# A change to a kernel

A Trainium2 kernel in Tile. Each change is traced through the code before it is run; then its result is given, and at the end why.

## The inputs

The reference program's inputs, by name, type and shape:

~~~text
x: float32 [4, 384, 32, 32]
L0_conv_x_proj_weight: float32 [4, 44, 384]
L0_conv_dt_projs_weight: float32 [4, 384, 12]
L0_conv_dt_projs_bias: float32 [4, 384]
L0_conv_A_logs: float32 [1536, 16]
L0_conv_Ds: float32 [1536]
L0_conv_ln_weight: float32 [384]
L0_conv_ln_bias: float32 [384]
L0_ffn_gate_w: float32 [384, 4]
L0_ffn_gate_b: float32 [4]
L0_ffn_w1: float32 [4, 384, 1536]
L0_ffn_b1: float32 [4, 1536]
L0_ffn_w2: float32 [4, 1536, 384]
L0_ffn_b2: float32 [4, 384]
L1_conv_w_qkv: float32 [512, 384]
L1_conv_w_out: float32 [384, 512]
L1_conv_b_out: float32 [384]
L1_ffn_c_fc_1: float32 [1536, 32]
L1_ffn_c_fc_2: float32 [1, 12]
L1_ffn_c_proj_1: float32 [32, 1536]
L1_ffn_c_proj_2: float32 [12, 1]
~~~

## The kernel

This version passes the check below. Parts that the changes do not touch are left out, as marked.

~~~python
from contextlib import ExitStack, nullcontext
import numpy as np
import concourse.bass as bass
import concourse.tile as tile
from concourse import mybir
from concourse.masks import make_identity
F32 = mybir.dt.float32
I32 = mybir.dt.int32
AF = mybir.ActivationFunctionType
ALU = mybir.AluOpType
AX = mybir.AxisListType
PSUM = bass.MemoryType.PSUM
DRAM = bass.MemoryType.DRAM
P = 128
B = 4
D = 384
DC = D // P
HW = 32
L = HW * HW
HF = 512
NH = L // HF
KG = 4
ORDER = (0, 1, 3, 2)
NS = 16
R = 12
XD = R + 2 * NS
XA = P // 2
XP = XA + XD
NE = 4
TOP = 2
HID = 1536
FC = HID // P
SLOT = 256
NROW = (TOP * L // P + NE - 1) * P
NFULL = TOP * L // SLOT
NHALF = (NROW - NFULL * SLOT) // P
NSLOT = NFULL + NHALF
HEADS = 8
HD = 64
LIMIT = 1e30
INNER = HEADS * HD
MB = L // P
DB = 32
NB = D // DB
NJ = P // DB
NG = NS // NJ
KR = 32
KJ = D // KR
_COLS = [
# ... lines 50 to 58 left out
COL = {}
# ... lines 60 to 63 left out
NCOL = _at
NARROW = {"kw": 8, "k12": 2, "k4": 5, "got": 1, "bb": 2}
WIDE = {"kw": 10, "k12": 3, "k4": 4, "got": 2, "bb": 2}
EXACT = {"kw": 4, "k12": 2, "k4": 4, "got": 2}
FORWARD = 20000
NARROW_BANKS = {"o": 1, "p": 3}
WIDE_BANKS = {"o": 2, "p": 6}
class Room:
    def __init__(self, tc, ctx, name, bufs):
        self.tc, self.name, self.bufs = tc, name, bufs
        self.sb = ctx.enter_context(tc.tile_pool(name=name, bufs=1, reuse_waits="tile"))
    def open_banks(self, ctx, banks):
        self.banks = banks
        self.ps = ctx.enter_context(
            self.tc.tile_pool(name=self.name + "_ps", bufs=1, space=PSUM, reuse_waits="tile")
        )
    def tile(self, shape, tag, name):
        return self.sb.tile(shape, F32, tag=tag, name=name, bufs=self.bufs.get(tag, 1))
    def bank(self, tag, name):
        return self.ps.tile([P, HF], F32, tag=tag, name=name, bufs=self.banks[tag])
def halves(i):
    return slice(i * HF, (i + 1) * HF)
class Body:
    def __init__(self, ctx, tc, a):
        self.tc, self.nc, self.a = tc, tc.nc, a
        nc = self.nc
        const = ctx.enter_context(tc.tile_pool(name="const", bufs=1))
        self.const = const
        nc.scalar.preload_act_table_set("natural_log_exp_and_others")
        self.cols = const.tile([P, NCOL], F32, tag="cols", name="cols")
        nc.scalar.dma_start(out=self.cols, in_=a["cols"])
        self.ident = const.tile([P, P], F32, tag="ident", name="ident")
        make_identity(nc, self.ident)
        self.ones = const.tile([P, P], F32, tag="ones", name="ones")
        nc.gpsimd.memset(self.ones, 1.0)
        self.eps5 = const.tile([P, 1], F32, tag="eps5", name="eps5")
        nc.gpsimd.memset(self.eps5, 1e-5)
        self.eps6 = const.tile([P, 1], F32, tag="eps6", name="eps6")
        nc.gpsimd.memset(self.eps6, 1e-6)
        self.minus1 = const.tile([P, 1], F32, tag="minus1", name="minus1")
        nc.gpsimd.memset(self.minus1, -1.0)
        self.c2mean = const.tile([P, 1], F32, tag="c2mean", name="c2mean")
# ... lines 106 to 108 left out
    def exp_again(self, ins):
        with self.tc.issue_after(ins), self.tc.high_priority():
            self.nc.scalar.preload_act_table_set("natural_log_exp_and_others")
    def inverse_root(self, out, var, eps, scale=1.0):
        self.nc.scalar.activation(out, var, AF.Ln, bias=eps, scale=scale)
        self.nc.scalar.activation(out, out, AF.Exp, scale=-0.5)
    def col(self, name, i):
        at = COL[name][0] + i
        return self.cols[:, at : at + 1]
    def layernorm(self, src, dst, eps, psum, work, parts=range(NH)):
        nc = self.nc
        for i in parts:
            sl = halves(i)
            mean = psum.tile([P, HF], F32, tag="ps", name="ln_mean")
# ... lines 123 to 129 left out
            for c in range(DC):
                sq = work.tile([P, HF], F32, tag="k2", name="ln_sq", bufs=6)
                nc.scalar.activation(sq, dst[:, c, sl], AF.Square)
                sqs.append(sq)
            var = psum.tile([P, HF], F32, tag="ps", name="ln_var")
# ... lines 135 to 139 left out
    def scan_layer(self, x1, between):
        nc, tc, a = self.nc, self.tc, self.a
        with ExitStack() as ctx:
            wp = ctx.enter_context(tc.tile_pool(name="s_w", bufs=1))
            work = ctx.enter_context(tc.tile_pool(name="s_work", bufs=1))
            dram = ctx.enter_context(tc.tile_pool(name="s_dram", bufs=3, space=DRAM))
            dap = ctx.enter_context(tc.tile_pool(name="s_da", bufs=2, space=PSUM))
            psum = ctx.enter_context(tc.tile_pool(name="s_ps", bufs=2, space=PSUM))
            wx = wp.tile([P, DC, KG // 2, XP], F32, tag="wx", name="wx")
            nc.scalar.dma_start(out=wx, in_=a["wx"].rearrange("(c p) k m -> p c k m", p=P))
            nega = wp.tile([P, KG * NB * NG], F32, tag="nega", name="nega")
# ... lines 151 to 153 left out
            dsum = wp.tile([P, DC], F32, tag="dsum", name="dsum")
# ... lines 155 to 158 left out
            sel = wp.tile([P, DB], F32, tag="sel", name="sel")
# ... lines 160 to 162 left out
            def start(b):
                x = work.tile([P, DC, L], F32, tag="u", name="u")
                src = a["x"][b].rearrange("(c p) l -> p c l", p=P)
                if b > 0:
                    nc.sync.dma_start(out=x, in_=src)
                    self.layernorm(x, x, self.eps6, psum, work)
                    return x
                for i in range(NH):
                    nc.sync.dma_start(out=x[:, :, halves(i)], in_=src[:, :, halves(i)])
                self.layernorm(x, x, self.eps6, psum, work, parts=[0])
                return x
            def finish(b, y, i):
                self.layernorm(y, y, self.eps5, psum, work, parts=[i])
                for c in range(DC):
# ... lines 177 to 181 left out
                    x = work.tile([P, HF], F32, tag="k2", name="x", bufs=6)
# ... lines 183 to 201 left out
            for n, unit in enumerate(units):
# ... lines 203 to 205 left out
                if n + 1 < len(units):
# ... lines 207 to 209 left out
                    project = self.project(units[n + 1], us[nb], wx, work, dram, psum, ahead)
                    next(project)
                if n % NH == 0:
                    carry = wp.tile([P, NB * NG], F32, tag=f"carry{n // NH % 2}", name="carry")
                if k == 0 and i == 0:
                    y = work.tile([P, DC, L], F32, tag="y", name="y")
                for c in range(DC):
                    acc = psum.tile([P, HF], F32, tag="ps", name="acc")
                    for _ in self.chunk(
                        unit, n % NH == 0, c, fed, carry, nega, sel, acc, work, dap
                    ):
                        next(project, None)
                    if k % 2 == 0:
                        ys = y[:, c, halves(i)]
                        out = acc
                    else:
                        w = slice(i * (HW // NH), (i + 1) * (HW // NH))
                        ys = y[:, c, :].rearrange("p (h w) -> p h w", h=HW)[:, :, w]
                        out = acc.rearrange("p (w h) -> p h w", h=HW)
                    if k == 0:
                        nc.vector.scalar_tensor_tensor(
                            ys, us[b][:, c, halves(i)], dsum[:, c : c + 1], out, op0=ALU.mult, op1=ALU.add
                        )
                    else:
                        nc.vector.tensor_add(ys, ys, out)
                if k == ORDER[-1]:
                    self.under_way.setdefault(b, fed[2])
                    finish(b, y, i)
                    if n + 1 == len(units) or units[n + 1][0] != b:
                        between(b)
    def project(self, unit, u, wx, work, dram, psum, made):
        nc, a = self.nc, self.a
# ... lines 242 to 244 left out
        def rows_of(c):
            if by_cols:
                return u[:, c, :].rearrange("p (h w) -> p h w", h=HW)[:, :, w]
            return u[:, c, halves(i)]
        def to_rows(ap):
            return ap.rearrange("p (w h) -> p h w", h=HW) if by_cols else ap
        def part(c):
            if by_cols:
                return u[:, c, :].rearrange("p (h w) -> p w h", h=HW)[:, w, :]
            return u[:, c, halves(i)]
        def split(ap):
            return ap.rearrange("p (w h) -> p w h", h=HW) if by_cols else ap
        def k2(name, shape=(P, HF)):
            return work.tile([*shape], F32, tag="k2", name=name, bufs=6)
# ... lines 259 to 261 left out
        if k < KG // 2:
            ps = psum.tile([P, HF], F32, tag="ps", name="xd_ps")
# ... lines 264 to 269 left out
            both = dram.tile([XP, HF], F32, tag=f"both{k}{i}", name="both")
            nc.sync.dma_start(out=both, in_=xd)
            self.kept[k, i] = both
        else:
            both = self.kept[k - KG // 2, i]
            nc.sync.dma_start(out=xd, in_=both)
# ... lines 276 to 279 left out
        for g in range(NG):
            bc = work.tile([P, 2, HF], F32, tag="bcs", name="bcs", bufs=5)
# ... lines 282 to 286 left out
        dd = dram.tile([2, D, HF], F32, tag="dd", name="dd")
        made += [bcs, dd]
        yield
        def begin(c):
            ps = psum.tile([P, HF], F32, tag="ps", name="dt_ps")
            nc.tensor.matmul(ps, wdt[:, c * P : (c + 1) * P], xd, start=True, stop=True)
            bias = self.col("dtb", k * DC + c)
            mag, one_e, lnw = k2("mag"), k2("one_e"), k2("lnw")
            relu = k2("relu") if b == 0 else ps
            nc.scalar.activation(mag, ps, AF.Abs, bias=bias)
            nc.scalar.activation(relu, ps, AF.Relu, bias=bias)
# ... lines 298 to 300 left out
            if b == 0:
                nc.scalar.activation(one_e, one_e, AF.Identity, bias=1.0, scale=-1.0)
                terms = [lnw, one_e, mag, relu]
                for t in terms:
                    nc.tensor.matmul(
                        ps, self.ident, t, start=(t is terms[0]), stop=(t is terms[-1])
                    )
            else:
                nc.scalar.activation(one_e, one_e, AF.Identity, bias=self.minus1)
            return ps, mag, one_e, lnw
        def behind(engine):
            if self.place_behind is None:
                return nullcontext()
            return self.tc.issue_after(self.place_behind[engine])
        for c in range(DC):
            ps, mag, one_e, lnw = begin(c)
            yield
            if b > 0:
                with behind("pool"):
                    nc.gpsimd.tensor_sub(mag, one_e, mag)
                    nc.gpsimd.tensor_sub(lnw, lnw, mag)
            yield
            d, du = mag, one_e
            rows = slice(c * P, (c + 1) * P)
            with behind("dve"):
                if b > 0:
                    nc.vector.tensor_add(ps, ps, lnw)
# ... lines 328 to 332 left out
    def chunk(self, unit, first, c, fed, carry, nega, sel, acc, work, dap):
# ... lines 334 to 337 left out
        for q in range(NJ // 2):
            pair = []
            at = c * P + q * 2 * DB
            for s in range(2):
                t = work.tile([P, 2, HF], F32, tag="dtr", name="dtr", bufs=7)
# ... lines 343 to 349 left out
        def run(ap):
            return ap[:, ::-1] if k >= 2 else ap
        last = 0 if k >= 2 else HF - 1
        for g in range(NG):
            bc = bcs[g]
            out = []
            for q in range(NJ // 2):
                bx = work.tile([P, 2, HF], F32, tag="bx", name="bx", bufs=6)
# ... lines 358 to 362 left out
                for j in range(2):
                    block = c * NJ + 2 * q + j
                    col = (k * NB + block) * NG + g
                    da = dap.tile([P, HF], F32, tag="da", name="da")
# ... lines 367 to 369 left out
                    hold = carry[:, at + j : at + j + 1]
                    h = bx[:, j, :] if q == 0 else da
                    nc.vector.tensor_tensor_scan(
                        run(h), run(da), run(bx[:, j, :]), 0.0 if first else hold,
                        ALU.mult, ALU.add,
                    )
                    if q == 1:
                        if first:
                            nc.vector.tensor_copy(hold, h[:, last : last + 1])
                        dve = nc.vector.tensor_mul(bx[:, j, :], h, cg).ins
                if q == 0:
                    if first:
                        for j in range(2):
                            nc.vector.tensor_copy(
# ... lines 384 to 396 left out
            self.place_behind = {"pool": pool, "dve": dve}
            yield
    def open_tail(self, ctx):
        nc, tc, a = self.nc, self.tc, self.a
        self.dram = ctx.enter_context(tc.tile_pool(name="t_dram", bufs=1, space=DRAM))
        self.x2 = [
            self.dram.tile([L, D], F32, tag=f"x2_{b}", name=f"x2_{b}") for b in range(B)
        ]
        self.sums = self.const.tile(
            [P, B, HEADS // 2, MB * 2, NH], F32, tag="sums", name="sums"
        )
        return Room(tc, ctx, "t", NARROW)
    def tail_batch(self, b, x1, room):
        if b == 0:
            self.moe_consts(room)
            self.route(b, x1, room)
        xc = self.first_layer(b, room)
        self.second_layer(b, xc, room, lambda: b + 2 < B and self.route(b + 1, x1, room))
    def first_layer(self, b, room):
        self.experts(b, self.slots, room)
        with self.tc.high_priority(offset=FORWARD):
            xt, xn = self.combine(b, *self.place, room)
            return self.prologue(xt, xn, room)
    def second_layer(self, b, xc, room, between):
        att = self.attention(xc, self.sums[:, b], room)
        between()
        with self.tc.high_priority(offset=FORWARD):
            self.last_layers(b, att, room)
    def overflow(self, room):
        nc = self.nc
        flag = self.const.tile([1, 1], I32, tag="flag", name="flag")
        top = room.tile([P, 1], "top", "top")
        nc.vector.tensor_reduce(
            top, self.sums.rearrange("p b t m i -> p (b t m i)"), AX.X, ALU.max
        )
        ps = room.bank("p", "top_ps")
        nc.tensor.matmul(ps[:1, :P], top, self.ident, start=True, stop=True)
        nc.vector.tensor_reduce(top[:1, :], ps[:1, :P], AX.X, ALU.max)
        nc.vector.tensor_scalar(flag, top[:1, :], LIMIT, None, op0=ALU.is_gt)
        return flag
    def tokens(self, b):
        return self.x2[b].rearrange("(m p) d -> p m d", p=P)
    def stats(self, xt, eps, room):
        nc = self.nc
        st = room.tile([P, MB, 6], "st", "st")
        mv = room.tile([P, MB, 2], "mv", "mv")
        rstd = room.tile([P, MB], "rstd", "rstd")
        for m in range(MB):
            nc.vector.bn_stats(st[:, m, :], xt[:, m, :])
            nc.vector.bn_aggr(mv[:, m, :], st[:, m, :])
        self.inverse_root(rstd, mv[:, :, 1], eps)
        return mv[:, :, 0], rstd
    def less_mean(self, mean, rstd, room, tag):
        less = room.tile([P, MB], tag, "less")
        ps = room.bank("p", "less_ps")[:, :MB]
        self.nc.scalar.copy(ps, rstd)
        self.nc.vector.scalar_tensor_tensor(less, mean, -1.0, ps, op0=ALU.mult, op1=ALU.mult)
        return less
    def moe_consts(self, room):
        nc, a, wp = self.nc, self.a, self.const
        turn = wp.tile([P, DC, P + NE], F32, tag="turn", name="turn")
        wg = turn[:, :, P:]
        nc.sync.dma_start(out=wg, in_=a["wg"].rearrange("(c p) e -> p c e", p=P))
        for c in range(DC):
            nc.vector.tensor_copy(turn[:, c, :P], self.ident)
        ps = room.bank("p", "wg_ps")
        for c in range(DC):
            nc.tensor.matmul(ps[:, :NE], self.ones, wg[:, c, :], start=(c == 0), stop=(c == DC - 1))
        for c in range(DC):
            nc.vector.scalar_tensor_tensor(
                wg[:, c, :], ps[:, :NE], -1.0 / D, wg[:, c, :], op0=ALU.mult, op1=ALU.add
            )
        self.turn = turn
        bg = wp.tile([P, NE], F32, tag="bg", name="bg")
        nc.sync.dma_start(out=bg, in_=a["bg"].partition_broadcast(P))
        self.bg = bg
        def count(name, shape, pattern, base=0, channel=0):
            i = wp.tile([P, *shape], I32, tag=name, name=name + "_i")
            nc.gpsimd.iota(i, pattern=pattern, base=base, channel_multiplier=channel)
            f = i.bitcast(F32)
            nc.vector.tensor_copy(f, i)
            return f
        before = count("before", [P], [[1, P]], channel=-1)
        nc.vector.tensor_scalar(before, before, 0.0, None, op0=ALU.is_gt)
        self.before = before
        lower = count("lower", [NE, NE], [[1, NE], [-1, NE]])
        nc.vector.tensor_scalar(lower, lower, 0.0, None, op0=ALU.is_gt)
        self.lower = lower
        self.full = count("full", [L // P], [[P, L // P]])
        self.slot_at = count("slot_at", [NSLOT], [[1, NSLOT]])
        size = NROW
        self.zero = wp.tile([P, P], F32, tag="zero", name="zero")
        nc.gpsimd.memset(self.zero, 0.0)
        self.rows, self.made = [], []
        for b in range(B):
            self.rows.append(self.dram.tile([size, D], F32, tag=f"rows{b}", name=f"rows{b}"))
            self.made.append(self.dram.tile([size, D], F32, tag=f"made{b}", name=f"made{b}"))
    def clear(self, b):
        nc = self.nc
        self.zeroed = []
        for at in range(0, NROW, P):
            ins = nc.sync.dma_start(
                out=self.rows[b][at : at + P, :].rearrange("p (c d) -> p c d", c=DC),
                in_=self.zero.unsqueeze(1).to_broadcast([P, DC, P]),
            ).ins
            self.depend(ins, self.under_way[b])
            self.zeroed.append(ins)
    def depend(self, later, earlier):
        self.tc.add_manual_dep(
            later, earlier.name,
            mybir.DependencyInfo(mybir.DependencyClass.Sync, mybir.DependencyReason.DATA),
            reason="order",
        )
    def route(self, b, x1, room):
        self.clear(b)
        with self.tc.high_priority(offset=FORWARD):
            self.place, self.slots = self.spread(b, x1, room)
    def spread(self, b, x1, room):
        nc = self.nc
        src = x1[b].rearrange("(c p) l -> p c l", p=P)
        st = room.tile([P, MB, 6], "r_st", "st")
        mv = room.tile([P, MB, 2], "r_mv", "mv")
        rstd = room.tile([P, MB], "r_rstd", "rstd")
        sc = room.tile([P, MB, NE], "sc", "sc")
        def evict(ps, xt, sc):
            ps = ps[:, :, : DC * (P + NE)].rearrange("p o (c e) -> p o c e", c=DC)
            nc.scalar.copy(xt.rearrange("p o (c e) -> p o c e", c=DC), ps[:, :, :, :P])
            nc.vector.tensor_reduce(
                sc, ps[:, :, :, P:].rearrange("p o c e -> p o e c"), AX.X, ALU.add
            )
        for m in [*range(MB // 2, MB, 2), *range(0, MB // 2, 2)]:
            x = room.tile([P, DC, 2 * P], "k4", "x")
            nc.sync.dma_start(out=x, in_=src[:, :, m * P : (m + 2) * P])
            xt = room.tile([P, 2, D], "k4", "xt")
            for o in range(2):
                ps = room.bank("p", "tt_ps")
                cols = slice(o * P, (o + 1) * P)
                for c in range(DC):
                    nc.tensor.matmul(
                        ps[:, c * (P + NE) : (c + 1) * (P + NE)], x[:, c, cols], self.turn[:, c, :],
                        start=True, stop=True,
                    )
                evict(ps.unsqueeze(1), xt[:, o : o + 1, :], sc[:, m + o : m + o + 1, :])
            for o in range(2):
                nc.vector.bn_stats(st[:, m + o, :], xt[:, o, :])
                nc.vector.bn_aggr(mv[:, m + o, :], st[:, m + o, :])
            nc.sync.dma_start(out=self.tokens(b)[:, m : m + 2, :], in_=xt)
        self.inverse_root(rstd, mv[:, :, 1], self.eps5)
        nc.vector.tensor_mul(sc, sc, rstd.unsqueeze(2).to_broadcast([P, MB, NE]))
        nc.vector.tensor_add(sc, sc, self.bg.unsqueeze(1).to_broadcast([P, MB, NE]))
        less = self.less_mean(mv[:, :, 0], rstd, room, "r_less")
        pos, gate, expert = self.places(sc, room)
        placed = []
        for m in range(MB):
            if m % 2 == 0:
                xt = room.tile([P, 2, D], "k4", "xt")
                nc.sync.dma_start(out=xt, in_=self.tokens(b)[:, m : m + 2, :])
            nc.scalar.activation(
                xt[:, m % 2, :], xt[:, m % 2, :], AF.Identity,
                bias=less[:, m : m + 1], scale=rstd[:, m : m + 1],
            )
            for k in range(TOP):
                put = nc.gpsimd.indirect_dma_start(
                    out=self.rows[b][:, :],
                    out_offset=bass.IndirectOffsetOnAxis(ap=pos[:, k, m : m + 1], axis=0),
                    in_=xt[:, m % 2, :], in_offset=None,
                ).ins
                for other in placed:
                    self.tc.declare_no_dep(put, other, reason="rows of different tokens")
                for other in self.zeroed:
                    self.depend(put, other)
                placed.append(put)
        return (pos, gate), (expert, placed)
    def places(self, sc, room):
        nc = self.nc
        nt = MB
        area = room.bank("o", "places")
        used_up = [0]
        def small(shape):
            lo = used_up[0]
            used_up[0] = lo + int(np.prod(shape[1:]))
            letters = "abcd"[: len(shape) - 1]
            return area[:, lo : used_up[0]].rearrange(
                f"p ({' '.join(letters)}) -> p {' '.join(letters)}",
                **dict(zip(letters, shape[1:])),
            )
        def over(v):
            return v.unsqueeze(2).to_broadcast([P, nt, NE])
# ... lines 585 to 595 left out
        above = room.tile(shape, "g_above", "g_above")
# ... lines 597 to 601 left out
        rank = room.tile([P, nt, NE], "g_rank", "g_rank")
# ... lines 603 to 605 left out
        for k in range(TOP):
            nc.vector.tensor_scalar(chosen[:, k], number, float(k), None, op0=ALU.is_equal)
        nc.vector.tensor_scalar(rank, number, float(TOP), None, op0=ALU.is_lt)
        nc.vector.tensor_mul(prob, prob, rank)
        nc.vector.tensor_reduce(red, prob, AX.X, ALU.add)
        nc.vector.tensor_scalar_add(red, red, 1e-9)
        part = room.tile([P, nt], "g_red", "g_red")
        nc.vector.reciprocal(part, red)
        nc.vector.tensor_mul(sc, prob, over(part))
        ps = room.bank("p", "cnt_ps")
        n = nt * NE
        flat = rank.rearrange("p m e -> p (m e)")
# ... lines 618 to 621 left out
        run = room.tile([P, nt, NE], "g_run", "g_run")
# ... lines 623 to 628 left out
        need = room.tile([P, NE, ns], "g_need", "g_need")
# ... lines 630 to 634 left out
        blocks = room.tile([P, NE], "g_blocks", "g_blocks")
# ... lines 636 to 640 left out
        first = room.tile([P, 2, NE + 1], "g_first", "g_first")
        nc.vector.memset(first[:, :, :1], 0.0)
        for e in range(NE):
            nc.vector.tensor_add(first[:, :, e + 1], first[:, :, e], used[:, :, e])
        pairs, odd = first[:, 0], first[:, 1]
        more = room.tile([P, 1], "g_more", "g_more")
        nc.vector.tensor_scalar(more, pairs[:, NE:], float(NFULL), None, op0=ALU.is_gt)
        at = cnt[:, 0]
        nc.vector.tensor_add(at, at, run[:, :nt, :])
        full, back = room.tile([P, NE], "g_full", "g_full"), small([P, NE])
# ... lines 651 to 663 left out
        )
        nc.vector.tensor_scalar(full, used[:, 0], float(SLOT), None, op0=ALU.mult)
        ends = room.tile([P, nt, NE], "g_ends", "g_ends")
        nc.vector.tensor_tensor(
# ... lines 668 to 674 left out
        row = room.tile([P, nt, NE], "g_row", "g_row")
        nc.vector.tensor_add(row, at, ends)
        pick = room.tile([P, 2, TOP, nt, NE], "g_pick", "g_pick")
# ... lines 678 to 685 left out
        pos = room.sb.tile([P, TOP, nt], I32, tag="g_pos", name="g_pos", bufs=2)
        nc.vector.tensor_copy(pos, picked[:, 0])
        def later(n, before, name):
            flags = room.tile([P, n, NE - 1], "g_" + name, "g_" + name)
            nc.vector.tensor_tensor(
                flags, self.slot_at[:, :n].unsqueeze(2).to_broadcast([P, n, NE - 1]),
                before[:, 1:NE].unsqueeze(1).to_broadcast([P, n, NE - 1]), op=ALU.is_ge,
            )
            return flags
        ef = room.tile([P, NSLOT], "g_ef", "g_ef")
# ... lines 696 to 698 left out
        half = room.tile([P, 2, NHALF], "g_half", "g_half")
# ... lines 700 to 707 left out
        expert = room.sb.tile([P, NSLOT], I32, tag="g_expert", name="g_expert", bufs=2)
        nc.vector.tensor_copy(expert, ef)
        weight = room.tile([P, TOP, nt], "g_weight", "g_weight")
        nc.vector.tensor_copy(weight, picked[:, 1])
        return pos, weight, expert
    def experts(self, b, routed, room):
        nc, a = self.nc, self.a
        rows, made = self.rows[b], self.made[b]
        expert, placed = routed
        nw = 4
        wf = FC // nw
        def fetch(s):
            e = nc.values_load(
                expert[0:1, s : s + 1], engines=[mybir.EngineType.SP], min_val=0, max_val=NE - 1
            )
            one = bass.ds(e, 1)
            bb = room.tile([P, FC + D], "bb", "bb")
            nc.sync.dma_start(out=bb, in_=a["bb"][one].rearrange("e p x -> (e p) x"))
            w1, w2 = [], []
            for q in range(nw):
                w = room.tile([P, DC, wf * P], "kw", "w1")
# ... lines 729 to 734 left out
            for q in range(nw):
                w = room.tile([P, wf, D], "kw", "w2")
# ... lines 737 to 743 left out
        def extent(s):
            full = min(s, NFULL)
            return full * SLOT + (s - full) * P, SLOT if s < NFULL else P
        def gather(s):
            at, size = extent(s)
            xs = room.tile([P, size // P, D], "k4", "xs")
            got = nc.sync.dma_start(
                out=xs, in_=rows[at : at + size, :].rearrange("(t p) d -> p t d", p=P)
            ).ins
            for put in placed:
                self.depend(got, put)
            xc = room.tile([P, DC, size], "k4", "xc")
            for lo in range(0, DC, HF // size):
                ps = room.bank("p", "xc_ps").rearrange("p (r l) -> p r l", l=size)
                n = min(HF // size, DC - lo)
                for c in range(lo, lo + n):
                    for t in range(size // P):
# ... lines 761 to 763 left out
                        )
                nc.vector.tensor_copy(xc[:, lo : lo + n, :], ps[:, :n, :])
            return xc
        weights, xc = fetch(0), gather(0)
        for s in range(NSLOT):
            w1, w2, bb = weights
            at, size = extent(s)
            hs = room.tile([P, FC, size], "k12", "hs")
            n = HF // size
            for f in range(0, FC, n):
                ps = room.bank("p", "h_ps").rearrange("p (r l) -> p r l", l=size)
                for r in range(n):
                    for c in range(DC):
                        nc.tensor.matmul(
                            ps[:, r, :], w1[(f + r) // wf][:, c, (f + r) % wf * P : ((f + r) % wf + 1) * P],
                            xc[:, c, :], start=(c == 0), stop=(c == DC - 1),
                        )
                for r in range(n):
# ... lines 782 to 785 left out
            if s + 1 < NSLOT:
                weights, xc = fetch(s + 1), gather(s + 1)
            y = room.tile([P, size // P, D], "k4", "y")
            for t in range(size // P):
                out = room.bank("o", "y_ps")
                for f in range(FC):
                    nc.tensor.matmul(
# ... lines 793 to 795 left out
                nc.vector.tensor_add(y[:, t, :], out[:, :D], bb[:, FC:])
            queue = nc.sync if s + 1 < NSLOT else nc.scalar
            queue.dma_start(
                out=made[at : at + size, :].rearrange("(t p) d -> p t d", p=P), in_=y
            )
    def combine(self, b, pos, gate, room):
        nc = self.nc
        xt = room.tile([P, MB, D], "k12", "xt")
        nc.sync.dma_start(out=xt, in_=self.tokens(b))
        diag = []
        for k in range(TOP):
            d = room.tile([P, MB, P], "k4", "diag")
            nc.gpsimd.tensor_mul(
                d, self.ident.unsqueeze(1).to_broadcast([P, MB, P]),
                gate[:, k, :].unsqueeze(2).to_broadcast([P, MB, P]),
            )
            diag.append(d)
        got = []
        for m in range(MB):
            got.append(room.tile([P, TOP, D], "kw", "got"))
            for k in range(TOP):
                nc.gpsimd.indirect_dma_start(
                    out=got[m][:, k, :], out_offset=None, in_=self.made[b][:, :],
                    in_offset=bass.IndirectOffsetOnAxis(ap=pos[:, k, m : m + 1], axis=0),
                )
        for m in range(MB):
            ps = room.bank("p", "w_ps")[:, :D]
            for k in range(TOP):
                nc.tensor.matmul(
                    ps, diag[k][:, m, :], got[m][:, k, :], start=(k == 0), stop=(k == TOP - 1)
                )
            nc.vector.tensor_add(xt[:, m, :], xt[:, m, :], ps)
        nc.sync.dma_start(out=self.tokens(b), in_=xt)
        return xt, [got[m][:, 0, :] for m in range(MB)]
    def prologue(self, xt, xn, room):
        nc = self.nc
        mean, rstd = self.stats(xt, self.eps6, room)
        less = self.less_mean(mean, rstd, room, "less")
        for m in range(MB):
            nc.scalar.activation(
                xn[m], xt[:, m, :], AF.Identity, bias=less[:, m : m + 1], scale=rstd[:, m : m + 1]
            )
        xc = room.tile([P, DC, L], "k12", "xc")
        for i in range(NH):
            for c in range(DC):
                ps = room.bank("p", "tc_ps")
                for j in range(HF // P):
                    nc.tensor.transpose(
                        ps[:, j * P : (j + 1) * P], xn[i * (HF // P) + j][:, c * P : (c + 1) * P],
                        self.ident,
                    )
                nc.scalar.copy(xc[:, c, halves(i)], ps)
        return xc
    def attention(self, xc, sums, room):
        nc, a = self.nc, self.a
        def project(t):
            wq = room.tile([P, DC, P], "got", "wqkv")
            nc.sync.dma_start(
                out=wq, in_=a["wqkv"][:, t * P : (t + 1) * P].rearrange("(c p) e -> p c e", p=P)
            )
            w = room.tile([P, L], "kw", "w")
            for i in range(NH):
                ps = room.bank("p", "w_ps")
                for c in range(DC):
                    nc.tensor.matmul(
                        ps, wq[:, c, :], xc[:, c, halves(i)], start=(c == 0), stop=(c == DC - 1)
                    )
                nc.scalar.copy(w[:, halves(i)], ps)
            vt = room.tile([P, MB, P], "kw", "vt")
            for i in range(NH):
                ps = room.bank("p", "v_ps")
                for j in range(HF // P):
                    m = i * (HF // P) + j
                    nc.tensor.transpose(
                        ps[:, j * P : (j + 1) * P], w[:, m * P : (m + 1) * P], self.ident
                    )
                nc.scalar.copy(
                    vt[:, i * (HF // P) : (i + 1) * (HF // P), :].rearrange("p m e -> p (m e)"), ps
                )
            return w, vt
        def scores(t, w, i, j, before):
            ex = room.tile([P, 2, HF], "k4", "ex")
            banks, done = [room.bank("p", "s_ps") for _ in range(2)], []
            for o, ps in enumerate(banks):
                rows = slice(o * HD, (o + 1) * HD)
                ins = nc.tensor.matmul(
                    ps, w[rows, j * P : (j + 1) * P], w[rows, halves(i)], start=True, stop=True
                ).ins
                if o == 0 and before is not None:
                    self.depend(ins, before)
            for o, ps in enumerate(banks):
                done.append(nc.scalar.activation(
                    ex[:, o, :], ps, AF.Exp, scale=HD**-0.5,
                    accum_out=sums[:, t, 2 * j + o, i : i + 1],
                ).ins)
            return ex, done
        def divide(t, att):
            inv = room.tile([P, 2 * MB], "inv", "inv")
            nc.vector.tensor_reduce(inv, sums[:, t], AX.X, ALU.add)
            nc.vector.reciprocal(inv, inv)
            for i in range(NH):
                ps = room.bank("p", "bc_ps")
                for j in range(HF // P):
                    m = i * (HF // P) + j
                    for o in range(2):
                        at = 2 * m + o
                        nc.tensor.matmul(
                            ps[o * HD : (o + 1) * HD, j * P : (j + 1) * P],
                            inv[:, at : at + 1].to_broadcast([P, HD]), self.ident,
                            start=True, stop=True,
                        )
                nc.vector.tensor_mul(att[:, halves(i)], att[:, halves(i)], ps)
        steps = [(t, i, j) for t in range(HEADS // 2) for i in range(NH) for j in range(MB)]
        made = [project(0)]
        ahead = scores(0, made[0][0], 0, 0, None)
        atts = []
        for n, (t, i, j) in enumerate(steps):
            ex, (early, last) = ahead
            if i == 0 and j == 0:
                atts.append(room.tile([P, L], "kw", "att"))
                if t + 1 < HEADS // 2:
                    made.append(project(t + 1))
            if n + 1 < len(steps):
                t2, i2, j2 = steps[n + 1]
                ahead = scores(t2, made[t2][0], i2, j2, early)
            if j == 0:
                out = room.bank("o", "o_acc")
            for o in range(2):
                cols = slice(o * HD, (o + 1) * HD)
                ins = nc.tensor.matmul(
                    out[cols, :], made[t][1][:, j, cols], ex[:, o, :],
                    start=(j == 0), stop=(j == MB - 1),
                ).ins
                if o == 0:
                    self.depend(ins, last)
            if j == MB - 1:
                nc.scalar.copy(atts[t][:, halves(i)], out)
                if i == NH - 1:
                    divide(t, atts[t])
        return atts
    def last_layers(self, b, att, room):
        nc, a = self.nc, self.a
        nq = P // KR
        nt = INNER // P
        wa = room.tile([P, nt - 1, D], "kw", "wa")
        nc.sync.dma_start(out=wa, in_=a["wa"].rearrange("p (t d) -> p t d", d=D))
        wb = room.tile([P, 2, D], "kw", "wb")
        nc.sync.dma_start(out=wb, in_=a["wb"].rearrange("p (t d) -> p t d", d=D))
        wc = room.tile([P, 3, D], "kw", "wc")
        nc.sync.dma_start(out=wc, in_=a["wc"].rearrange("p (t d) -> p t d", d=D))
        wz = wb[:, 1, :]
        nc.vector.tensor_scalar(wz, wz, self.c2mean, None, op0=ALU.subtract)
        fc1 = wc[:, 0, :].rearrange("p (q m) -> p q m", m=P)
        pj1 = wc[:, 1, :].rearrange("p (f r) -> p f r", r=KR)
# ... lines 950 to 955 left out
        x2 = room.tile([P, DC, L], "k12", "x2")
        zs = []
        for i in range(NH):
            part = []
            for m in range(i * (HF // P), (i + 1) * (HF // P), 2):
                part.append(room.tile([P, 2, D], "k4", "xt"))
                nc.sync.dma_start(out=part[-1], in_=self.tokens(b)[:, m : m + 2, :])
            for c in range(DC):
                ps = room.bank("p", "o_ps")
                chunk = slice(c * P, (c + 1) * P)
                for t in range(nt):
                    w = wa[:, t, chunk] if t < nt - 1 else wb[:, 0, chunk]
                    nc.tensor.matmul(ps, w, att[t][:, halves(i)], start=(t == 0), stop=False)
                for j in range(HF // P):
                    nc.tensor.matmul(
# ... lines 971 to 975 left out
                )
            mean = room.bank("p", "x2_mean")
            for c in range(DC):
                nc.tensor.matmul(
                    mean, self.ones, x2[:, c, halves(i)], start=(c == 0), stop=(c == DC - 1)
                )
            sq = room.tile([P, DC, HF], "k12", "x2_sq")
            for c in range(DC):
# ... lines 984 to 986 left out
                nc.scalar.activation(sq[:, c, :], sq[:, c, :], AF.Square)
            zp = room.bank("p", "z_ps")
            for c in range(DC):
                nc.tensor.matmul(
                    zp, wz[:, c * P : (c + 1) * P], x2[:, c, halves(i)],
                    start=(c == 0), stop=(c == DC - 1),
                )
            var = room.bank("p", "x2_var")
            for c in range(DC):
                nc.tensor.matmul(var, self.ones, sq[:, c, :], start=(c == 0), stop=(c == DC - 1))
            z = room.tile([P, HF], "k4", "z")
            self.inverse_root(z, var, self.eps5, scale=1.0 / D)
            nc.vector.tensor_mul(z, z, zp)
            zs.append(z)
        ng = 6
        def hidden(i, at):
            hs = room.tile([P, ng, HF], "k12", "hs")
            early = None
            for f in range(at, at + ng, 2):
                banks = [room.bank("p", "h_ps") for _ in range(2)]
                for o, ps in enumerate(banks):
                    rows = slice((f + o) % nq * KR, ((f + o) % nq + 1) * KR)
                    ins = nc.tensor.matmul(
                        ps, fc1[rows, (f + o) // nq, :], zs[i][rows, :], start=True, stop=True
                    ).ins
                    if o == 0 and early is not None:
                        self.depend(ins, early)
                done = [
                    nc.scalar.copy(hs[:, f - at + o, :], ps).ins for o, ps in enumerate(banks)
                ]
                early = done[0]
            self.exp_again(nc.scalar.activation(hs, hs, AF.Gelu).ins)
            return hs
        for i in range(NH):
            out = room.bank("o", "f_acc")
            for at in range(0, FC, ng):
                hs = hidden(i, at)
                for f in range(at, at + ng):
                    nc.tensor.matmul(
                        out[f % nq * KR : (f % nq + 1) * KR, :], pj1[:, f, :], hs[:, f - at, :],
                        start=(f < nq), stop=(f >= FC - nq),
                    )
            y = room.tile([P, HF], "k4", "fy")
            nc.vector.tensor_copy(y, out)
            for c in range(DC):
                ps = room.bank("p", "fo_ps")
                nc.tensor.matmul(ps, pj2[:, c * P : (c + 1) * P], y, start=True, stop=True)
                o = room.tile([P, HF], "k4", "out")
                nc.vector.tensor_add(o, ps, x2[:, c, halves(i)])
                nc.sync.dma_start(out=a["out"][b][c * P : (c + 1) * P, halves(i)], in_=o)
    def second_layer_exact(self):
        nc, tc, a = self.nc, self.tc, self.a
        with ExitStack() as ctx:
            wp = ctx.enter_context(tc.tile_pool(name="e_w", bufs=1))
            work = ctx.enter_context(tc.tile_pool(name="e_work", bufs=2))
            self.wqkv = wp.tile([P, DC, INNER], F32, tag="wqkv", name="wqkv")
            nc.sync.dma_start(out=self.wqkv, in_=a["wqkv"].rearrange("(c p) e -> p c e", p=P))
            vt = wp.tile([P, MB, HEADS // 2, 2, P], F32, tag="vt", name="vt")
# ... lines 1045 to 1047 left out
            for b in range(B):
                xc = work.tile([P, DC, L], F32, tag="xc", name="xc", bufs=1)
                att = work.tile([P, HEADS // 2, L], F32, tag="att", name="att", bufs=1)
                with ExitStack() as part:
                    room = Room(tc, part, f"e{b}", EXACT)
                    room.open_banks(part, NARROW_BANKS)
                    xt = room.tile([P, MB, D], "k12", "xt")
                    nc.sync.dma_start(out=xt, in_=self.tokens(b))
                    xn = [xt[:, m, :] for m in range(MB)]
                    nc.vector.tensor_copy(xc, self.prologue(xt, xn, room))
                with ExitStack() as part:
                    psum = part.enter_context(tc.tile_pool(name=f"e{b}_a", bufs=2, space=PSUM))
                    self.attention_exact(xc, att, work, psum)
                with ExitStack() as part:
                    room = Room(tc, part, f"e{b}_", EXACT)
                    room.open_banks(part, NARROW_BANKS)
                    self.last_layers(b, [att[:, t, :] for t in range(HEADS // 2)], room)
    def attention_exact(self, xn, att, work, psum):
        nc, wqkv, vt = self.nc, self.wqkv, self.vt
        for m in range(MB):
            ps = psum.tile([P, HEADS // 2, 2, HD], F32, tag="p", name="v_ps")
# ... lines 1069 to 1075 left out
        def project(t):
            wk = [work.tile([HD + 1, L], F32, tag="wk", name="wk", bufs=3) for _ in range(2)]
            wq = [work.tile([HD + 1, L], F32, tag="wq", name="wq", bufs=3) for _ in range(2)]
            for o in range(2):
                nc.gpsimd.memset(wk[o][HD:, :], 1.0)
            for i in range(NH):
                ps = psum.tile([P, HF], F32, tag="p", name="w_ps")
                for c in range(DC):
                    nc.tensor.matmul(
                        ps, wqkv[:, c, t * P : (t + 1) * P], xn[:, c, halves(i)],
                        start=(c == 0), stop=(c == DC - 1),
                    )
                for o in range(2):
                    rows = ps[o * HD : (o + 1) * HD, :]
                    nc.vector.tensor_copy(wk[o][:HD, halves(i)], rows)
                    nc.scalar.mul(wq[o][:HD, halves(i)], rows, HD**-0.5)
            return list(zip(wk, wq))
        def maxima(wk, wq):
            neg = work.tile([P, MB], F32, tag="neg", name="neg")
            for j in range(MB):
                ps = psum.tile([P, L], F32, tag="s", name="max_ps")
# ... lines 1097 to 1102 left out
            for i in range(NH):
                ps = psum.tile([P, HF], F32, tag="p", name="row_ps")
# ... lines 1105 to 1111 left out
        def weigh(h, wk, wq):
            out = psum.tile([P, L], F32, tag="o", name="o_acc", bufs=1)
            def weights(j):
                ps = psum.tile([P, L], F32, tag="s", name="s_ps")
                for i in range(NH):
                    nc.tensor.matmul(
                        ps[:, halves(i)], wk[:, j * P : (j + 1) * P], wq[:, halves(i)],
                        start=True, stop=True,
                    )
                ex = work.tile([P, L], F32, tag="k4", name="ex", bufs=8)
                nc.scalar.activation(ex, ps, AF.Exp)
                return ex
            ahead = weights(0)
            for j in range(MB):
# ... lines 1126 to 1128 left out
                for i in range(NH):
# ... lines 1130 to 1132 left out
                    )
            own = slice(0, HD) if h % 2 == 0 else slice(HD, P)
            sums = slice(HD, P) if h % 2 == 0 else slice(0, HD)
            inv = work.tile([P, L], F32, tag="inv", name="inv", bufs=1)
            nc.vector.reciprocal(inv[own, :], out[sums, :])
            nc.vector.tensor_mul(att[own, h // 2, :], out[own, :], inv[own, :])
        pending = None
        for t in range(HEADS // 2):
            for o, (wk, wq) in enumerate(project(t)):
                maxima(wk, wq)
                if pending is not None:
                    weigh(*pending)
                pending = (2 * t + o, wk, wq)
        weigh(*pending)
def build(nc, a):
    with tile.TileContext(nc, schedule_with_timeline_sim=True) as tc, ExitStack() as ctx:
        body = Body(ctx, tc, a)
        dram = ctx.enter_context(tc.tile_pool(name="x1", bufs=1, space=DRAM))
        x1 = [dram.tile([D, L], F32, tag=f"x1_{b}", name=f"x1_{b}") for b in range(B)]
        with ExitStack() as tail:
            room = body.open_tail(tail)
            def between(b):
                if b > 0:
                    body.tail_batch(b - 1, x1, room)
            with ExitStack() as banks:
                room.open_banks(banks, NARROW_BANKS)
                body.scan_layer(x1, between)
                wide = Room(tc, tail, "w", WIDE)
                wide.open_banks(banks, NARROW_BANKS)
                body.route(B - 1, x1, wide)
                xc = body.first_layer(B - 1, wide)
            with ExitStack() as banks:
                wide.open_banks(banks, WIDE_BANKS)
                body.second_layer(B - 1, xc, wide, lambda: None)
                flag = body.overflow(wide)
        over = nc.values_load(flag[0:1, 0:1], min_val=0, max_val=1)
        with tc.If(over > 0):
            body.second_layer_exact()
def layouts(inputs):
    i = {k: np.asarray(v) for k, v in inputs.items()}
    def vec(v, lead):
        return np.moveaxis(v.reshape(*lead, P, -1), len(lead), 0).reshape(P, -1)
    packed = {
        "alog": np.ascontiguousarray(
# ... lines 1177 to 1199 left out
    arrays = {
# ... lines 1201 to 1208 left out
        "bb": np.concatenate(
            [
                i["L0_ffn_b1"].reshape(NE, FC, P).transpose(0, 2, 1),
                np.broadcast_to(i["L0_ffn_b2"][:, None, :], (NE, P, D)),
            ],
            axis=2,
# ... lines 1215 to 1217 left out
        "wb": np.concatenate(
            [wout[-1], np.tile(wz, (1, nq)).reshape(DC, P, P).transpose(1, 0, 2).reshape(P, -1)],
            axis=1,
        ),
        "wc": np.concatenate(
            [
                fc1.reshape(KR, FC // nq, nq, P).transpose(2, 0, 1, 3).reshape(P, -1),
                i["L1_ffn_c_proj_1"].T.reshape(FC, P, KR).transpose(1, 0, 2).reshape(P, -1),
                np.tile(eye.T, (nq, 1)),
# ... lines 1227 to 1231 left out
def kernel(**inputs):
# ... lines 1233 to 1236 left out
    a = {
        k: nc.dram_tensor(f"in_{k}", v.shape, mybir.dt.from_np(v.dtype), kind="ExternalInput").ap()
        for k, v in arrays.items()
    }
    a["out"] = nc.dram_tensor("out_0", (B, D, L), F32, kind="ExternalOutput").ap()
# ... lines 1242 to 1245 left out
~~~

## The check

Each version is built for the chip and then run in the instruction-level simulator with its race detector on. The run must end, and the outputs must be finite and agree with the reference within bounds. A version can fail by a data race, a semaphore race, a deadlock, NaN or inf, wrong values, a read of memory that it has not written, or a refusal by the build. The simulator fills memory that was never written with NaN and refuses most reads of bytes that still belong to an earlier tile. Tile gives a tile its slot at its first write; tiles of one tag take their slots in the order in which the code first writes them, while other ready work may be reordered; a deadlock over slots is found when the kernel is built.

## Change 1, to the kernel above

~~~diff
--- before.py
+++ after.py
@@ -418,10 +418,9 @@
             xt, xn = self.combine(b, *self.place, room)
             return self.prologue(xt, xn, room)
     def second_layer(self, b, xc, room, between):
-        att = self.attention(xc, self.sums[:, b], room)
-        between()
+        att = self.attention(xc, self.sums[:, b], room, None)
         with self.tc.high_priority(offset=FORWARD):
-            self.last_layers(b, att, room)
+            self.last_layers(b, att, room, between if b == 0 else None)
     def overflow(self, room):
         nc = self.nc
         flag = self.const.tile([1, 1], I32, tag="flag", name="flag")
@@ -509,7 +508,7 @@
         )
     def route(self, b, x1, room):
         self.clear(b)
-        with self.tc.high_priority(offset=FORWARD):
+        with nullcontext() if b == 1 else self.tc.high_priority(offset=FORWARD):
             self.place, self.slots = self.spread(b, x1, room)
     def spread(self, b, x1, room):
         nc = self.nc
@@ -846,7 +845,7 @@
                     )
                 nc.scalar.copy(xc[:, c, halves(i)], ps)
         return xc
-    def attention(self, xc, sums, room):
+    def attention(self, xc, sums, room, between=None):
         nc, a = self.nc, self.a
         def project(t):
             wq = room.tile([P, DC, P], "got", "wqkv")
@@ -928,12 +927,14 @@
                 ).ins
                 if o == 0:
                     self.depend(ins, last)
+            if between is not None and n == len(steps) - MB:
+                between()
             if j == MB - 1:
                 nc.scalar.copy(atts[t][:, halves(i)], out)
                 if i == NH - 1:
                     divide(t, atts[t])
         return atts
-    def last_layers(self, b, att, room):
+    def last_layers(self, b, att, room, between=None):
         nc, a = self.nc, self.a
         nq = P // KR
         nt = INNER // P
@@ -998,6 +999,8 @@
             self.inverse_root(z, var, self.eps5, scale=1.0 / D)
             nc.vector.tensor_mul(z, z, zp)
             zs.append(z)
+        if between is not None:
+            between()
         ng = 6
         def hidden(i, at):
             hs = room.tile([P, ng, HF], "k12", "hs")
@@ -1018,7 +1021,7 @@
             self.exp_again(nc.scalar.activation(hs, hs, AF.Gelu).ins)
             return hs
         for i in range(NH):
-            out = room.bank("o", "f_acc")
+            out = room.bank("o" if between is None or i > 0 else "p", "f_acc")
             for at in range(0, FC, ng):
                 hs = hidden(i, at)
                 for f in range(at, at + ng):
~~~

### Trace

1. The hunks in order.
 - `second_layer`: the `between()` call after attention goes. `attention` is passed `None`, and `last_layers` gets `between if b == 0 else None`.
 - `route`: `with nullcontext() if b == 1 else self.tc.high_priority(offset=FORWARD):` wraps `spread`. It touches priority only.
 - `attention`: new parameter `between=None`.
 - `attention`, step loop: a call guarded by `between is not None and n == len(steps) - MB`.
 - `last_layers`: new parameter `between=None`.
 - `last_layers`, after the loop that fills `zs`: `between()` if given. This places a whole `route` (tags k4, r_*, g_*, sc, banks "o" and "p", DRAM `rows`, `x2`) there.
 - `f_acc`: tag "p" instead of "o" when `between` is given and `i == 0`.

2. The callers of `second_layer`. In `build`, `between(b)` runs `body.tail_batch(b - 1, x1, room)` for b = 1, 2, 3, which gives tail batches 0, 1 and 2. Batch 3 goes through `body.route(B - 1, x1, wide)`, `first_layer`, and `second_layer(B - 1, xc, wide, lambda: None)`. `tail_batch` passes `lambda: b + 2 < B and self.route(b + 1, x1, room)`. With B = 4:
 - batch 0: 2 < 4, so the lambda, when called, runs `route(1)`.
 - batch 1: 3 < 4, so it runs `route(2)`.
 - batch 2: 4 < 4 is false, so nothing runs.
 `route(0)` runs in `tail_batch` under `if b == 0:`. The old code thus routed batches 0, 1, 2 and 3 once each.

3. The new callers. In `second_layer`, attention receives the literal `None`, so its new block is dead for every batch. `last_layers` receives the callable only for b == 0. For b = 1 the callable is dropped. Does any other line call `route(2)`? The printed calls are `self.route(b, x1, room)` under `b == 0`, the lambda, and `body.route(B - 1, x1, wide)` with B - 1 = 3. `scan_layer` is partly left out, but its printed tail calls only `between(b)`, and it is untouched by the diff. So `route(2)` is no longer run. The consequence is followed in step 7.

4. Batch 0 first, since it is reached earlier. `route(1)` now sits after `zs`. Are its inputs made? `tail_batch(0)` is called from `between(1)`, after `finish(1, y, i)` in the code, and `self.under_way.setdefault(b, fed[2])` has set key 1 before it. So `clear(1)` finds its key and x1[1] has its writers recorded. `moe_consts` made `rows[1]` and the constants in the same `tail_batch(0)`. These inputs hold.

5. Slots during that `route(1)`. NARROW gives k4 five slots. `zs` holds two of them (`z` for i = 0 and 1), still to be read by `hidden`. The first loop of `spread` takes `x` and `xt`, both "k4", on each of four trips. Three slots remain for a first trip, a middle trip and the last, and each tile is released by its own readers (transposing matmuls for `x`; `bn_stats` and the store for `xt`). The second loop takes one `xt` for each two m. Does any of these wait for a later tile? None reads `hs` or `f_acc`, so three slots suffice with slots taken from those that are free. Tag k12 is not used in the printed lines of `spread`. `x2` keeps one k12 slot and the second serves `hs` afterwards, because `x2_sq` is finished by the `var` matmuls. In `last_layers` the weights wa, wb and wc are in "kw", which `spread` does not ask for. Parts of `places` are left out, so its unseen lines are not counted.

6. Banks. NARROW_BANKS is one "o" and three "p". `places` takes the only "o" bank; its last printed reader is the copy of `picked`, if that lies there (its definition is left out). The o_acc of attention was released by `nc.scalar.copy(atts[t][:, halves(i)], out)`. In `last_layers`, `f_acc` for i = 0 takes a "p" bank. Can `hidden` starve beside it? `hidden` holds two "p" banks per pair and releases them by its copies. With `f_acc` held, 1 + 2 = 3, which is exactly the three. The first write of `f_acc` comes after the first `hidden` call's six banks in code order, and its accumulation runs across `hidden(0, 6)` with two banks left for that call. Then `nc.vector.tensor_copy(y, out)` frees it, and `fo_ps` follows. For i = 1 the tag is "o" again. The two tags have the same shape `[P, HF]`, so the four 32-row groups written by `out[f % nq * KR : ...]` are as before. The Trainium skill on PSUM says `first_mm` clears bits over a bank and the quadrants written; each group has its own quadrant, so moving the bank changes nothing there. No circular wait follows from the printed lines.
 The priority hunk: `last_layers` is already under `high_priority`, so `nullcontext()` just drops a second raise. Order among dependent instructions does not come from it.

7. Batch 1, then batch 2. `tail_batch(1)` runs `experts(1, self.slots)` with the slots of `route(1)`, correctly, and its `second_layer` drops the lambda. `self.place` and `self.slots` therefore still hold batch 1's values when `tail_batch(2)` starts. `first_layer(2)` calls `self.experts(2, self.slots, room)`, and there `rows, made = self.rows[b], self.made[b]` picks `rows2`. `gather(0)` issues `nc.sync.dma_start(out=xs, in_=rows[at : at + size, :]...)` with at = 0 and size = 256.
 Who writes `rows2`? Only `clear`, through `out=self.rows[b][at : at + P, :]`, and `spread`, through the indirect store `out=self.rows[b][:, :]`. Both are reached only by `route(2)`. Neither the first trip (rows 0 to 255), a middle slot, nor the last half slot has a writer. `moe_consts` only calls `self.dram.tile(...)` and stores nothing; each batch has its own tag, so no other batch's tile lends its data.
 The dependencies `self.depend(got, put)` point to batch 1's puts, which have already been issued, so they are satisfiable and cause no hang by themselves.

8. The same gap a second time. `combine(2)` loads `xt` from `self.tokens(2)`, that is `x2_2`. The writer before it would be `nc.sync.dma_start(out=self.tokens(b)[:, m : m + 2, :], in_=xt)` in `spread(2)`, which is absent. It also takes batch 1's `pos` and `gate`. Had the memory held finite values, the output would still be wrong. NaN through the expert matmuls would follow, but the unwritten read in `gather` precedes both effects.

9. Batch 3 for completeness. `route(3)` is called directly in `build`, and its `second_layer` gets `lambda: None` with b = 3, so `last_layers` receives `None` and `f_acc` uses "o". Nothing is lost there.

10. Weighing. The batch 0 move looks sound on the printed lines. The dropped `route(2)` is certain on every schedule. It is met first at batch 2's first gather, as a read of the DRAM tile `rows2` that nothing has written. NaN in later values and wrong values are only consequences. How the builder treats a tile whose first access is a read is not shown, which leaves some chance that the report has another form. The forecast is a failure by a read of memory never written.

Verdict before the run: it reads memory that it has not written, or goes out of bounds (chance of passing: 2 in 100).

### Result

The version produced NaN or inf.

~~~text
NonfiniteError: rows2_7755 has 98304 nan elements, 100%
~~~

## Trying a fix

Steps 3 and 7 found this: `route(2)` is dropped. The message's 98304 NaN elements are 256 rows of D = 384, `gather(0)` reading `rows2`. Batch 1 needs its `between()` back after attention; inside attention, `places` would want the sole "o" bank that `o_acc` holds.

~~~diff
--- before.py
+++ after.py
@@ -420,4 +420,6 @@
     def second_layer(self, b, xc, room, between):
         att = self.attention(xc, self.sums[:, b], room, None)
+        if b > 0:
+            between()
         with self.tc.high_priority(offset=FORWARD):
             self.last_layers(b, att, room, between if b == 0 else None)
~~~

Batch 1 again routes batch 2 at the place where the passing kernel did, so `rows2`, `x2_2`, `place` and `slots` get their values. Batches 2 and 3 call lambdas that do nothing. Batch 0 keeps its later `route(1)`. The remaining risk is that move: three free "k4" slots beside `zs`, and `f_acc` with two `h_ps` banks filling the three "p" banks. Both counts close on the printed lines, so a pass is likely. Chance of passing: 88 in 100.

The patched version passed the check.

By the code, batch 2 is routed again and batch 0's `route(1)` runs in `last_layers` with `f_acc` in a "p" bank, and this passes the check; the patched version was not run on a chip. The patch cures the fault. It keeps batch 0's later `route(1)`, but the hook in `attention` stays unused: batch 1 calls `between()` after attention, as before the change. That a call from the hook would block on the "o" bank was not tested.

## Why change 1 failed

What decides the case is the fill of never-written memory with NaN, stated with the check; the missing call comes from the code. Before the change, `second_layer` called `between()` for every batch, with no condition on `b`, so batches 0 and 1 had the `rows` tile of the next batch cleared and filled before that batch's `gather`.

A chip would be harmed too (not run): the code gives batch 2 rows that nothing wrote and batch 1's placement.

The trace in hindsight. The forecast was right about the cause. The result words it as NaN, while step 10 worded it as a read of never-written memory; step 10's own doubt about another form is settled that way. Steps 3 and 7, which decide the case, hold.

Step 8's second fault, `x2_2` loaded before any store to it and batch 1's `pos` and `gate` reused, follows from the same missing call; the patched version lacks it, because `spread(2)` runs again. Steps 5 and 6 rest partly on left-out lines of `places`. The patched version keeps batch 0's move and the bank of `f_acc` unchanged, so its pass bears out their conclusion that the move brings no deadlock, though not each slot count by itself.

To carry over. When a change moves a callback from one call site to another under a condition on the batch, list for each batch which site still calls it, and for each buffer the callback writes, find the writer before its first read.
